# A change to a kernel

A Trainium2 kernel in raw Bass. Each change is traced through the code before it is run; then its result is given, and at the end why.

## The inputs

The reference program's inputs, by name, type and shape:

~~~text
x: float32 [4, 512, 1024]
ctx_4096: float32 [4, 64, 1024]
mask_BxS2_ik0: int32 [4, 64]
L0_xattn_lora_B: float32 [8, 1024, 64]
L0_xattn_router_W: float32 [8, 1024]
L0_xattn_router_b: float32 [8]
L1_xattn_Wq: float32 [1024, 1024]
L1_xattn_bq: float32 [1024]
L1_xattn_Wk: float32 [1024, 1024]
L1_xattn_bk: float32 [1024]
L1_xattn_Wv: float32 [1024, 1024]
L1_xattn_bv: float32 [1024]
L1_xattn_Wo: float32 [1024, 1024]
L1_xattn_bo: float32 [1024]
L1_xattn_ln_g: float32 [1024]
L1_xattn_ln_b: float32 [1024]
~~~

## The kernel

This version passes the check below. Parts that the changes do not touch are left out, as marked.

~~~python
from contextlib import ExitStack
import concourse.bass as bass
from concourse import mybir
F32 = mybir.dt.float32
F32R = mybir.dt.float32r
I32 = mybir.dt.int32
U8 = mybir.dt.uint8
ALU = mybir.AluOpType
ACT = mybir.ActivationFunctionType
AX_X = mybir.AxisListType.X
P = 128
NB = 4
TOK = 512
TT = TOK // P
H = 1024
HALF = H // 2
KC = H // P
NH = 32
HD = H // NH
HPC = P // HD
V = 64
R = 64
NR = 8
RC = NR * R // P
LOG = R + NR
SCALE = float(HD) ** -0.5
LORA_SCALE = 32.0 / R
FAR = 3.0e38
EPS = 1e-5
WARM = 22
U = 256
TU = U // P
UNITS = NB * TOK // U
CHUNKS = UNITS * KC
TILES = NB * TOK // P
GROUPS = 2 * TILES
STEPS = CHUNKS + 22
ACT_HEADS = 4
EXPS = ACT_HEADS + 1
BASE = 6144
AT_W_HI = BASE
AT_W_LO = AT_W_HI + 32768
AT_ACT = AT_W_LO + 32768
AT_B = AT_ACT + 32768
AT_X = AT_B + 32768
AT_U = AT_X + 16384
AT_U_SB = AT_U + 16384
AT_SIGN = AT_U_SB + 4096
AT_FINITE = AT_SIGN + 8192
AT_H_T = AT_FINITE + 1024
AT_HN = AT_H_T + 6144
AT_QS = AT_HN + 4096
AT_STAGE = AT_QS + 8192
AT_A_RHS = AT_STAGE + 16384
AT_BO = AT_A_RHS + 2304
SEQ = ([("K", k) for k in range(5)] + [("B", k) for k in range(RC)] + [("K", k) for k in range(5, KC)]
       + [("V", k) for k in range(KC)] + [("Q", k) for k in (0, 1, 3, 4, 5, 6, 7, 2)])
PLACE = {what: n for n, what in enumerate(SEQ)}
def slot_of(what, k):
    return k if what == "Q" else 5 + (k if what == "K" else KC + k) % 3
def first_phase():
    def split(what, *ks):
        return [("split", PLACE[what, k]) for k in ks]
    def up(i, c):
        return ([("rows", i, c - 1)] if c else []) + [("update", i, c)]
    def query(i, g, *ks):
        return [("query", i, g, k) for k in ks]
    out = [("context_in", 0)] + split("K", 0) + [("context_in", 1)] + split("K", 1) + [("keys", 0)] + split("K", 2)
    out += [("adapter",), ("keys", 1)] + split("K", 3) + [("keys", 2)] + split("K", 4) + [("keys", 3), ("route", 0)]
    out += split("B", 0, 1) + [("keys", 4)] + split("B", 2, 3) + split("K", 5) + [("keys", 5)] + split("K", 6)
    out += [("expand", 0, 0), ("keys", 6)] + split("K", 7) + [("expand", 0, 1), ("keys", 7), ("keys_out",)]
    out += up(0, 0) + split("V", 0) + [("values", 0)] + split("V", 1) + [("mask",), ("values", 1)] + split("V", 2) + up(0, 1)
    out += [("values", 2), ("turn", 0), ("turn", 1)] + split("V", 3) + [("values", 3)] + split("V", 4) + up(0, 2)
    out += [("values", 4), ("turn", 2), ("turn", 3)] + split("V", 5) + up(0, 3) + [("values", 5)] + split("V", 6)
    out += [("values", 6)] + split("V", 7) + up(0, 4) + split("Q", 0) + [("values", 7), ("values_out",)] + split("Q", 1)
    for i in range(NB):
        ks = (0, 1, 3, 4, 5, 6, 7, 2) if i == 0 else range(KC)
        for n, k in enumerate(ks):
            out += query(i, 0, k)
            if i == 0 and n < 6:
                out += split("Q", ks[n + 2])
            if n in (0, 1):
                out += up(i, 5 + n)
            if n == (2 if i == 0 else 3):
                out += up(i, 7)
                if i == NB - 1:
                    return out
            if n == 4:
                out += [("rows", i, 7), ("flush", i)]
            if i in (1, 2) and n >= 4:
                out += [("output_weight", 8 * (i - 1) + 2 * (n - 4) + h) for h in range(2)]
        out += [("query_out", i, 0), ("route", i + 1)]
        for k in range(KC):
            out += query(i, 1, k)
            if k in (1, 2):
                out += [("expand", i + 1, k - 1)]
            if k == 7:
                out += [("query_out", i, 1)]
            if k >= 3:
                out += up(i + 1, k - 3)
def second_phase():
    last = NB - 1
    left = {0: [("query", last, 0, 4), ("rows", last, 7), ("flush", last)], 1: [("query", last, 0, 5)],
            2: [("query", last, 0, 6)], 3: [("query", last, 0, 7), ("query_out", last, 0)]}
    for n in range(8):
        pair, k = n // 4, n % 4
        left[4 + n] = [("pair", pair, 2 * k), ("pair", pair, 2 * k + 1)] + ([("pair_out", pair)] if k == 3 else [])
    out = []
    for s in range(STEPS):
        out += left.get(s, []) + [("step", s)]
    return out
def run(stages):
    for what, *index in first_phase() + [("zero",)] + second_phase():
        if what in stages:
            stages[what](*index)
def live(n, total):
    return 0 <= n < total
def wait(eng, sem, value):
    if value > 0:
        eng.wait_ge(sem, value)
def output_group(s):
    p, c = s // KC, s % KC
    return (4 * (p - 1), c % 2) if c >= 6 else (4 * (p - 2) + 1 + c // 2, c % 2)
def xattn_kernel(nc, xT, ctxT, mask, BT, rWT, rb, WqT, bq, WkT, bk, WvT, bv, WoT, bo, ln_g, ln_b, out):
# ... lines 125 to 128 left out
    h_d = nc.dram_tensor("h_rows", (NB, TOK, H), F32, kind="Internal").ap()
    q_d = nc.dram_tensor("q_cols", (NB, KC, P, 2, TOK), F32, kind="Internal").ap()
    k_d = nc.dram_tensor("keys", (2, NB, P, KC, V), F32, kind="Internal").ap()
    v_d = nc.dram_tensor("values", (2, NB * V, H), F32, kind="Internal").ap()
    o_d = nc.dram_tensor("output_weights", (2, KC, P, H), F32, kind="Internal").ap()
# ... lines 134 to 137 left out
    with ExitStack() as ctx:
        def sb(name, shape, dt=F32):
            return ctx.enter_context(nc.sbuf_tensor(name, shape, dt))
        def at(name, shape, offset, dt=F32):
            return nc.alloc_sbuf_tensor_at(name, shape, dt, offset=offset)
        def sem(name):
            return ctx.enter_context(nc.semaphore(name))
        ident = sb("ident", [P, P])
        bq_c = sb("bq_c", [P, KC])
        bv_c = sb("bv_c", [P, KC])
# ... lines 148 to 175 left out
        x_sb = at("x_sb", [P, KC, TOK], AT_X)
# ... lines 177 to 181 left out
        finite = [at(f"finite{k}", [P, TOK], AT_FINITE + 512 * k, U8) for k in range(2)]
        h_t = [at(f"h_t{k}", [P, TOK], AT_H_T + 2048 * k) for k in range(3)]
# ... lines 184 to 187 left out
        bo_b = at("bo_b", [P, H], AT_BO)
# ... lines 189 to 191 left out
        bk_b = at("bk_b", [P, H], AT_W_HI + 4096)
        kv_sb = [at(f"kv_sb{k}", [P, 2, HALF], (AT_W_HI, AT_W_LO)[k] + 2 * 4096, F32R) for k in range(2)]
        k_rows = at("k_rows", [P, 2, H], AT_QS)
        mask_i = at("mask_i", [P, NB * V], AT_HN, I32)
        wo_raw = [at(f"wo_raw{k}", [P, HALF], AT_STAGE + 2048 * k) for k in range(2)]
        wo_sb = at("wo_sb", [P, 2, HALF], AT_STAGE + 4096, F32R)
        kbd = [at(f"kbd{n}", [P, KC, HPC * V], AT_B + 8192 * k, F32R) for k, n in enumerate(("_hi", "_lo"))]
        vbd = [at(f"vbd{n}", [P, KC, 2, P], AT_B + 16384 + 8192 * k, F32R) for k, n in enumerate(("_hi", "_lo"))]
        ctx_at = (AT_X, AT_ACT)
# ... lines 201 to 213 left out
        ps = ctx.enter_context(nc.psum_tensor("ps", [P, 8, 512], F32))
# ... lines 215 to 225 left out
        small_in, ctx_in, router_in, x_in = sem("small_in"), sem("ctx_in"), sem("router_in"), sem("x_in")
# ... lines 227 to 230 left out
        kvhi_done, kvlo_done = sem("kvhi_done"), sem("kvlo_done")
        kv_stored = [sem(f"kv_stored{k}") for k in range(2)]
        al_mm, route, route_exp = sem("al_mm"), sem("route"), sem("route_exp")
        u_ready, ut_mm, uhi_done, ulo_done = sem("u_ready"), sem("ut_mm"), sem("uhi_done"), sem("ulo_done")
        up_mm, t_ready, f_ready = sem("up_mm"), sem("t_ready"), sem("f_ready")
        sign_step, sign_ready, h_ready = sem("sign_step"), sem("sign_ready"), sem("h_ready")
# ... lines 237 to 239 left out
        block_mm, q_mm, qhi_done, q_copied = sem("block_mm"), sem("q_mm"), sem("qhi_done"), sem("q_copied")
        q_stored = [sem(f"q_stored{k}") for k in range(4)]
        wo_raw_in = [sem(f"wo_raw_in{k}") for k in range(2)]
        wohi_done, wolo_done, wo_stored = sem("wohi_done"), sem("wolo_done"), sem("wo_stored")
        slot_free = sem("slot_free")
        zeroed, gain_in = sem("zeroed"), sem("gain_in")
        k_in = [sem(f"k_in{k}") for k in range(2)]
# ... lines 247 to 260 left out
        ALL = NB * KC
        def split_part(both, n):
            what, k = SEQ[n]
            return both["B"][:, k, :] if what == "B" else both["W"][:, slot_of(what, k), :]
        def tile_at(s, c_tile, shift):
            return 2 * (s // KC - shift) + c_tile
        block = ctx.enter_context(nc.Block())
        @block.sync
        def _(sp):
            def load_weight(n):
                what, k = SEQ[n]
                wait(sp, stage_lo, n - 3)
                sp.dma_start(stage[n % 4][:], w_v[what][k]).then_inc(stage_in[n % 4], 16)
            def load_x(i, c):
                sp.dma_start(x_sb[:, c, :], x_v[i, c]).then_inc(x_in, 16)
            sp.dma_start(ctx_t[:], ctx_v).then_inc(ctx_in, 16)
            for n in range(3):
                load_weight(n)
            sp.dma_start(a_rhs[:, :, R:LOG], rWT.rearrange("(k p) n -> p k n", p=P)).then_inc(router_in, 16)
            sp.dma_start(rb_b[:], rb.unsqueeze(0).to_broadcast([P, NR])).then_inc(router_in, 16)
            load_weight(3)
            for c in range(KC):
                load_x(0, c)
            for dst, src in ((bq_c, bq), (bv_c, bv)):
                sp.dma_start(dst[:], src).then_inc(small_in, 16)
            sp.dma_start(mask_i[:], mask.rearrange("b v -> (b v)").unsqueeze(0).to_broadcast([P, NB * V])).then_inc(small_in, 16)
            sp.dma_start(bo_b[:], bo.unsqueeze(0).to_broadcast([P, H])).then_inc(small_in, 16)
            sp.dma_start(bk_b[:], bk.unsqueeze(0).to_broadcast([P, H])).then_inc(small_in, 16)
            def split(n):
                if n + 4 < len(SEQ):
                    load_weight(n + 4)
            def turn(r):
                t, half = r // 2, r % 2
                sp.wait_ge(kvlo_done, r + 1)
                for l in range(2):
                    rows = kv_sb[r % 2][:, l, :].bitcast(F32).rearrange("p (c b v) -> p c b v", c=KC // 2, b=2)
                    for b in range(2):
                        sp.dma_start(k_d[l, 2 * t + b, :, 4 * half:4 * half + 4, :], rows[:, :, b, :]).then_inc(kv_stored[r % 2], 16)
            def values_out():
                for g in range(4):
                    t, half = g // 2, g % 2
                    sp.wait_ge(kvlo_done, 4 + g + 1)
                    for l in range(2):
                        sp.dma_start(v_d[l, t * P:(t + 1) * P, half * HALF:(half + 1) * HALF],
                                     kv_sb[g % 2][:, l, :].bitcast(F32)).then_inc(kv_stored[g % 2], 16)
            def store_h(m):
                sp.wait_ge(hn_copied, m + 1)
                sp.dma_start(h_cols[m // KC, m % KC], hn_sb[m % 2][:]).then_inc(hn_stored[m % 2], 16)
            def update(i, c):
                if c:
                    store_h(KC * i + c - 1)
                if i + 1 < NB:
                    sp.wait_ge(h_ready, KC * i + c + 1)
                    load_x(i + 1, c)
            def flush(i):
                store_h(KC * i + KC - 1)
            def store_q(n):
                sp.wait_ge(q_copied, n + 1)
                sp.dma_start(q_d[n // KC, n % KC].rearrange("p l t -> p (l t)"),
                             q_sb[n % 4][:].bitcast(F32).rearrange("p l t -> p (l t)")).then_inc(q_stored[n % 4], 16)
            def query_out(i, g):
                for j in range(4):
                    store_q(KC * i + 4 * g + j)
            def pair_out(pair):
                for j in range(2):
                    store_q(ALL - 4 + 2 * pair + j)
            def load_raw(n):
                wait(sp, wolo_done, n - 1)
                sp.dma_start(wo_raw[n % 2][:], w_v["O"][n // 2, :, n % 2 * HALF:(n % 2 + 1) * HALF]).then_inc(wo_raw_in[n % 2], 16)
            def output_weight(n):
                if n == 0:
                    sp.wait_ge(stage_lo, len(SEQ))
                    load_raw(0)
                    load_raw(1)
                sp.wait_ge(wolo_done, n + 1)
                for l in range(2):
                    sp.dma_start(o_d[l, n // 2, :, n % 2 * HALF:(n % 2 + 1) * HALF],
                                 wo_sb[:, l, :].bitcast(F32)).then_inc(wo_stored, 16)
                if n + 2 < 2 * KC:
                    load_raw(n + 2)
                if n == 2 * KC - 1:
                    sp.wait_ge(wo_stored, 32 * 2 * KC)
                    load_output_weight(0)
            def load_output_weight(k):
                for l, dst in enumerate((wo_hi, wo_lo)):
                    sp.dma_start(dst[k][:].bitcast(F32), o_d[l, k]).then_inc(wo_in[k], 16)
            def load_keys(b, half):
                cs = slice(4 * half, 4 * half + 4)
                for l in range(2):
                    for j in range(HPC):
                        rows = slice(HD * j, HD * j + HD)
                        sp.dma_start(kbd[l][rows, cs, V * j:V * j + V].bitcast(F32), k_d[l, b, rows, cs, :]).then_inc(k_in[half], 16)
            def load_values(b, half):
                cs = slice(4 * half, 4 * half + 4)
                for l in range(2):
                    for g in range(2):
                        for s in range(2):
                            sp.dma_start(vbd[l][64 * s:64 * s + 64, cs, g, 64 * g + HD * s:64 * g + HD * s + HD].bitcast(F32),
                                         v_heads[l, b, g, s][:, cs, :]).then_inc(v_in[half], 16)
            def load_q(n):
                u, c = n // KC, n % KC
                a = KC * (u // 2) + c
                wait(sp, s_mm, n - 3)
                sp.wait_ge(q_stored[a % 4], 16 * (a // 4 + 1))
                sp.dma_start(qb[n % 4][:].bitcast(F32), q_d[u // 2, c, :, :, U * (u % 2):U * (u % 2) + U]).then_inc(q_in[n % 4], 16)
            def zero():
                for k in range(2):
                    sp.wait_ge(kv_stored[k], 192)
                sp.wait_ge(zeroed, 2)
                load_keys(0, 0)
                sp.wait_ge(sign_ready, ALL)
                sp.wait_ge(h_ready, ALL)
                load_q(0)
                load_q(1)
            def load_res(n):
                wait(sp, out_stored[n % 4], 16 * (n // 4))
                sp.dma_start(z_sb[n % 4][:], h_tiles[n]).then_inc(res_in[n % 4], 16)
            def store_out(n):
# ... lines 379 to 384 left out
            def step(s):
                c = s % KC
                if live(s + 1, CHUNKS) and s >= 1:
                    load_q(s + 1)
                if s == 1:
                    load_keys(0, 1)
                if s == 2:
                    sp.wait_ge(zeroed, 4)
                    load_values(0, 0)
                    load_values(0, 1)
                if s == 3:
                    sp.wait_ge(hn_copied, ALL)
                    sp.wait_ge(hlo_done, ALL)
                    load_output_weight(1)
                if 8 <= s < 11:
                    for k in (2 * (s - 8), 2 * (s - 8) + 1):
                        sp.wait_ge(slot_free, k + 1)
                        load_output_weight(2 + k)
                if s == 12:
                    sp.wait_ge(q_mm, ALL)
                    for k in range(2):
                        sp.wait_ge(hn_stored[k], 16 * ALL // 2)
                if s == 13:
                    for k in range(2):
                        sp.wait_ge(q_stored[k], 16 * ALL // 4)
                    sp.dma_start(g_b[:], ln_g.unsqueeze(0).to_broadcast([P, H])).then_inc(gain_in, 16)
                    sp.dma_start(lb_b[:], ln_b.unsqueeze(0).to_broadcast([P, H])).then_inc(gain_in, 16)
                b, m = (s + 2) // 16, (s + 2) % 16
                if 1 <= b < NB:
# ... lines 414 to 421 left out
                    if m == 8:
                        sp.wait_ge(pv_mm, 16 * b)
                        load_values(b, 1)
                for at_c, load, n in ((4, True, tile_at(s, 0, 1)), (0, True, tile_at(s, 1, 2)),
                                      (1, False, tile_at(s, 0, 3)), (5, False, tile_at(s, 1, 3))):
                    if c == at_c and live(n, TILES):
                        (load_res if load else store_out)(n)
            run({"split": split, "turn": turn, "values_out": values_out, "update": update, "flush": flush,
                 "query_out": query_out, "pair_out": pair_out, "output_weight": output_weight, "zero": zero, "step": step})
            for k in range(4):
                sp.wait_ge(out_stored[k], 16 * TILES // 4)
        @block.tensor
        def _(pe):
            def three(dst, pairs, first=True, last=True):
                n = len(pairs)
                for j, (lh, ll, rh, rl) in enumerate(pairs):
# ... lines 438 to 455 left out
            def keys(k):
                if k % 4 == 0:
                    pe.wait_ge(ctxlo_done, k // 4 + 1)
                project("K", k).then_inc(k_mm, 1)
            def values(k):
                project("V", k).then_inc(v_mm, 1)
            def turn(r):
                t, half = r // 2, r % 2
                if r == 0:
                    pe.wait_ge(ulo_done, TT)
                pe.wait_ge(k_copied, r + 1)
                wait(pe, kvlo_done, r)
                for j in range(4):
                    cols = slice(half * HALF + j * P, half * HALF + (j + 1) * P)
                    mm = pe.transpose(ps_turn[:, j * P:(j + 1) * P], k_rows[:, t, cols], ident[:])
                mm.then_inc(turn_mm, 1)
            def a_and_logits(i):
                if i == 0:
                    pe.wait_ge(a_step, 3)
                    pe.wait_ge(router_in, 32)
                    pe.wait_ge(ident_ready, 1)
                if i == 1:
                    pe.wait_ge(kvlo_done, 4)
                pe.wait_ge(x_in, 16 * KC * (i + 1))
                wait(pe, ulo_done, TT * i)
                for t in range(TT):
# ... lines 482 to 484 left out
                mm.then_inc(al_mm, 1)
            def expand(i, e):
                for t in (2 * e, 2 * e + 1):
                    pe.wait_ge(u_ready, TT * i + t + 1)
# ... lines 489 to 496 left out
            def update(i, c):
                m = KC * i + c
                if m == 0:
                    pe.wait_ge(stage_lo, PLACE["B", RC - 1] + 1)
                if c == 0:
                    pe.wait_ge(ulo_done, TT * (i + 1))
                wait(pe, t_ready, m - 1)
                cols = slice(c * P, (c + 1) * P)
                three(ps_up[c % 2], [(b_hi[:, j, cols], b_lo[:, j, cols], u_hi[:, j, :], u_lo[:, j, :])
                                     for j in range(RC)]).then_inc(up_mm, 1)
# ... lines 507 to 513 left out
            def query(i, g, k):
                if i == 0 and g == 0:
                    pe.wait_ge(stage_lo, PLACE["Q", k] + 1)
                    first, last = k == 0, k == 2
                else:
                    first, last = k == 0, k == KC - 1
                if g == 0:
                    pe.wait_ge(hlo_done, KC * i + k + 1)
                for j in range(4):
                    if first:
                        if i == 0 and g == 0:
                            pe.wait_ge(kvlo_done, 4 + j + 1)
                        else:
                            pe.wait_ge(q_copied, KC * i + 4 * g + j - 3)
                    cols = slice((4 * g + j) * P, (4 * g + j + 1) * P)
                    mm = three(ps_q[j], [(w_hi[:, k, cols], w_lo[:, k, cols], act_hi[:, k, :], act_lo[:, k, :])],
                               first=first, last=last)
                    if last:
                        mm.then_inc(q_mm, 1)
                if not last:
                    mm.then_inc(block_mm, 1)
# ... lines 535 to 608 left out
        def _(dve):
# ... lines 610 to 620 left out
            def split(n):
                dve.wait_ge(stage_hi, n + 1)
                dve.tensor_tensor(split_part({"B": b_lo, "W": w_lo}, n), stage[n % 4][:],
                                  split_part({"B": b_hi, "W": w_hi}, n), ALU.subtract).then_inc(stage_lo, 1)
            def keys_out():
                dve.wait_ge(small_in, 80)
                dve.wait_ge(k_mm, KC)
                for g in range(4):
                    cols = slice(g % 2 * HALF, (g % 2 + 1) * HALF)
                    dve.tensor_tensor(k_rows[:, g // 2, cols], ps_q[g], bk_b[:, cols], ALU.add).then_inc(k_copied, 1)
            def turn(r):
                dve.wait_ge(kvhi_done, r + 1)
                dve.tensor_tensor(kv_sb[r % 2][:, 1, :], ps_turn, kv_sb[r % 2][:, 0, :], ALU.subtract).then_inc(kvlo_done, 1)
            def values_out():
                for g in range(4):
                    dve.wait_ge(kvhi_done, 4 + g + 1)
                    dve.tensor_tensor(kv_sb[g % 2][:, 1, :], ps_q[g], kv_sb[g % 2][:, 0, :], ALU.subtract).then_inc(kvlo_done, 1)
            def mask_addend():
                flat = mask_f[:].rearrange("p b v -> p (b v)")
                dve.wait_ge(small_in, 80)
                dve.tensor_scalar(flat, mask_i[:], 0.0, None, ALU.not_equal).then_inc(mask_step, 1)
                dve.wait_ge(mask_step, 1)
                dve.tensor_reduce(n_set[:], mask_f[:], AX_X, ALU.add).then_inc(mask_step, 1)
                dve.wait_ge(mask_step, 2)
                dve.reciprocal(n_inv[:], n_set[:]).then_inc(mask_step, 1)
                dve.tensor_scalar(flat, mask_i[:], 0.0, FAR, ALU.is_equal, ALU.mult).then_inc(mask_step, 1)
                dve.wait_ge(mask_step, 4)
                dve.tensor_scalar(n_set[:], n_inv[:], 0.0, None, ALU.mult).then_inc(mask_step, 1)
                dve.wait_ge(mask_step, 5)
                dve.tensor_tensor(mask_f[:], mask_f[:], n_set[:].unsqueeze(2).to_broadcast([P, NB, V]), ALU.add).then_inc(mask_step, 1)
# ... lines 651 to 675 left out
            def h_low(m):
                dve.wait_ge(hhi_done, m + 1)
                dve.tensor_tensor(act_lo[:, m % KC, :], h_t[m % 3][:], act_hi[:, m % KC, :], ALU.subtract).then_inc(hlo_done, 1)
            def copy_h_rows(m):
                c = m % KC
                dve.wait_ge(hn_mm, m + 1)
                wait(dve, hn_stored[m % 2], 16 * (m // 2))
                dve.tensor_tensor(hn_sb[m % 2][:], ps_hn.rearrange("p (t n) -> p t n", t=TT),
                                  bo_b[:, c * P:(c + 1) * P].unsqueeze(1).to_broadcast([P, TT, P]), ALU.add).then_inc(hn_copied, 1)
            def update(i, c):
                m = KC * i + c
                t_c = x_sb[:, c, :]
                dve.wait_ge(up_mm, m + 1)
                dve.scalar_tensor_tensor(t_c, ps_up[c % 2], LORA_SCALE, t_c, ALU.mult, ALU.add).then_inc(t_ready, 1)
                wait(dve, sign_ready, m - 1)
                wait(dve, h_ready, m - 1)
                dve.wait_ge(t_ready, m + 1)
                dve.tensor_scalar(pos[m % 2][:], t_c, 0.0, 1e4, ALU.is_gt, ALU.mult).then_inc(sign_step, 1)
                dve.tensor_scalar(neg[m % 2][:], t_c, 0.0, -1e4, ALU.is_lt, ALU.mult).then_inc(sign_step, 1)
                if c:
                    h_low(m - 1)
                dve.tensor_scalar(finite[m % 2][:], t_c, 0.0, 0.0, ALU.mult, ALU.is_equal).then_inc(f_ready, 1)
                if c:
                    copy_h_rows(m - 1)
                dve.wait_ge(f_ready, m + 1)
                dve.wait_ge(sign_ready, m + 1)
                dve.copy_predicated(h_t[m % 3][:], finite[m % 2][:], t_c).then_inc(h_ready, 1)
            def flush(i):
                h_low(KC * i + KC - 1)
                copy_h_rows(KC * i + KC - 1)
            def q_low(n, bank):
                c = n % KC
                dve.wait_ge(qhi_done, n + 1)
                dve.scalar_tensor_tensor(q_sb[n % 4][:, 1, :], ps_q[bank], bq_c[:, c:c + 1], q_sb[n % 4][:, 0, :],
                                         ALU.add, ALU.subtract).then_inc(q_copied, 1)
            def query_out(i, g):
                for j in range(4):
                    q_low(KC * i + 4 * g + j, j)
            def pair_out(n):
                for j in range(2):
                    q_low(ALL - 4 + 2 * n + j, 2 + j)
            def output_weight(n):
                dve.wait_ge(wohi_done, n + 1)
                dve.tensor_tensor(wo_sb[:, 1, :], wo_raw[n % 2][:], wo_sb[:, 0, :], ALU.subtract).then_inc(wolo_done, 1)
            def scale_and_min(n):
                c = n % KC
                dve.wait_ge(s_mm, n + 1)
                wait(dve, pt_mm, n - 3)
                if n == 0:
                    dve.wait_ge(mask_step, 6)
                dve.scalar_tensor_tensor(s_sb[c % 4][:], ps_s[c % 2].rearrange("p (h v) -> p h v", v=V), -SCALE,
                                         mask_f[:, n // 16, :].unsqueeze(1).to_broadcast([P, TU * HPC, V]),
                                         ALU.mult, ALU.add).then_inc(s_scaled, 1)
                dve.wait_ge(s_scaled, n + 1)
                wait(dve, exp_done, EXPS * (n - 1))
                dve.tensor_reduce(s_min[c % 2][:], s_sb[c % 4][:], AX_X, ALU.min).then_inc(min_done, 1)
# ... lines 732 to 787 left out
                        stage_(n)
            run({"context_in": context_in, "adapter": adapter, "split": split, "keys_out": keys_out, "turn": turn,
                 "values_out": values_out, "mask": mask_addend, "route": router, "expand": expand, "update": update,
                 "flush": flush, "query_out": query_out, "pair_out": pair_out, "output_weight": output_weight, "step": step})
            z = z_sb[3][:, HALF:]
            dve.wait_ge(gain_in, 32)
            dve.wait_ge(norm_done, TILES)
            dve.tensor_tensor(z, z, g_b[:, HALF:], ALU.mult).then_inc(last_half, 1)
            dve.wait_ge(last_half, 1)
            dve.tensor_tensor(z, z, lb_b[:, HALF:], ALU.add).then_inc(last_half, 1)
        @block.scalar
        def _(act):
# ... lines 800 to 804 left out
            def split(n):
                what, k = SEQ[n]
                act.wait_ge(stage_in[n % 4], 16 * (n // 4 + 1))
                if what == "K":
                    wait(act, k_mm, k - 2)
                if what == "V" and k < 3:
                    act.wait_ge(k_mm, KC + k - 2)
                if what == "V" and k >= 3:
                    act.wait_ge(v_mm, k - 2)
                if what == "Q" and k == 1:
                    act.wait_ge(k_copied, 4)
                if what == "Q" and k == 2:
                    for j in range(2):
                        act.wait_ge(kv_stored[j], 192)
                if what == "Q" and k >= 3:
                    act.wait_ge(v_mm, KC)
                act.activation(split_part({"B": b_hi, "W": w_hi}, n), stage[n % 4][:], ACT.Copy).then_inc(stage_hi, 1)
            def turn(r):
                act.wait_ge(turn_mm, r + 1)
                wait(act, kv_stored[r % 2], 64 * (r // 2))
                act.activation(kv_sb[r % 2][:, 0, :], ps_turn, ACT.Copy).then_inc(kvhi_done, 1)
            def values_out():
                act.wait_ge(v_mm, KC)
                for g in range(4):
                    act.wait_ge(kv_stored[g % 2], 128 + 32 * (g // 2))
                    act.activation(kv_sb[g % 2][:, 0, :], ps_q[g], ACT.Copy).then_inc(kvhi_done, 1)
            def router_exp(i):
                act.wait_ge(route, 7 * i + 4)
                act.activation(lg[:], lg[:], ACT.Exp).then_inc(route_exp, 1)
            def expand(i, e):
                wait(act, up_mm, KC * i)
                for t in (2 * e, 2 * e + 1):
                    act.wait_ge(ut_mm, TT * i + t + 1)
                    act.activation(u_hi[:, :, t * P:(t + 1) * P], ps_u[t % 2].rearrange("p (j n) -> p j n", j=RC),
                                   ACT.Copy).then_inc(uhi_done, 1)
            def update(i, c):
                m = KC * i + c
                act.wait_ge(h_ready, m + 1)
                if i >= 1 and c < KC - 1:
                    act.wait_ge(block_mm, 14 * (i - 1) + 7 + c + 1)
                if i >= 1 and c == KC - 1:
                    act.wait_ge(q_mm, KC * i)
                act.activation(act_hi[:, c, :], h_t[m % 3][:], ACT.Copy).then_inc(hhi_done, 1)
            def q_high(n, bank):
                c = n % KC
                act.wait_ge(q_mm, n + 1)
                wait(act, q_stored[n % 4], 16 * (n // 4))
                act.activation(q_sb[n % 4][:, 0, :], ps_q[bank], ACT.Identity, bias=bq_c[:, c:c + 1]).then_inc(qhi_done, 1)
            def query_out(i, g):
                if i == 0 and g == 0:
                    act.wait_ge(small_in, 80)
                for j in range(4):
                    q_high(KC * i + 4 * g + j, j)
            def pair_out(n):
                for j in range(2):
                    q_high(ALL - 4 + 2 * n + j, 2 + j)
            def output_weight(n):
                act.wait_ge(wo_raw_in[n % 2], 16 * (n // 2 + 1))
                wait(act, wo_stored, 32 * n)
                act.activation(wo_sb[:, 0, :], wo_raw[n % 2][:], ACT.Copy).then_inc(wohi_done, 1)
            def exponential(n):
                c = n % KC
                act.wait_ge(min_done, n + 1)
                wait(act, inv_done, n - 1)
                for h in range(ACT_HEADS):
                    act.activation(s_sb[c % 4][:, h, :], s_sb[c % 4][:, h, :], ACT.Exp, bias=s_min[c % 2][:, h:h + 1],
                                   scale=-1.0, accum_out=s_sum[c % 2][:, h:h + 1]).then_inc(exp_done, 1)
                rest = s_sb[c % 4][:, ACT_HEADS:, :]
                act.wait_ge(sub_done, n + 1)
                act.activation(rest, rest, ACT.Exp, scale=-1.0).then_inc(exp_done, 1)
# ... lines 875 to 906 left out
                    if c == at_c and live(n, TILES):
                        stage_(n)
            run({"context_in": context_in, "split": split, "turn": turn, "values_out": values_out, "route": router_exp,
                 "expand": expand, "update": update, "query_out": query_out, "pair_out": pair_out,
                 "output_weight": output_weight, "step": step})
        @block.gpsimd
        def _(pool):
# ... lines 914 to 929 left out
            def update(i, c):
                signs(KC * i + c)
            def zero():
                pool.wait_ge(up_mm, ALL)
                for z in (kbd[0], kbd[1], vbd[0], vbd[1]):
                    pool.memset(z[:].bitcast(F32), 0.0).then_inc(zeroed, 1)
# ... lines 936 to 970 left out
def kernel(x, ctx_4096, mask_BxS2_ik0, L0_xattn_lora_B, L0_xattn_router_W, L0_xattn_router_b, L1_xattn_Wq, L1_xattn_bq,
# ... lines 972 to 978 left out
    def columns(a):
        return lay(np.asarray(a).reshape(KC, P), 1, 0)
# ... lines 981 to 993 left out
    args = [nc.dram_tensor(n, a.shape, mybir.dt.from_np(a.dtype), kind="ExternalInput").ap() for n, a in arrays.items()]
    out = nc.dram_tensor("out", (NB, TOK, H), F32, kind="ExternalOutput").ap()
# ... lines 996 to 999 left out
~~~

## The check

Each version is built for the chip and then run in the instruction-level simulator with its race detector on. The run must end, and the outputs must be finite and agree with the reference within bounds. A version can fail by a data race, a semaphore race, a deadlock, NaN or inf, wrong values, a read of memory that it has not written, or a refusal by the build. The simulator fills memory that was never written with NaN and refuses most reads of bytes that still belong to an earlier tile.

## Change 1, to the kernel above

~~~diff
--- before.py
+++ after.py
@@ -53,58 +53,56 @@
 AT_STAGE = AT_QS + 8192
 AT_A_RHS = AT_STAGE + 16384
 AT_BO = AT_A_RHS + 2304
-SEQ = ([("K", k) for k in range(5)] + [("B", k) for k in range(RC)] + [("K", k) for k in range(5, KC)]
-       + [("V", k) for k in range(KC)] + [("Q", k) for k in (0, 1, 3, 4, 5, 6, 7, 2)])
+AT_WO_SB = AT_BO + 4096
+Q_FIRST = (0, 1, 3, 4, 5, 6, 7, 2)
+SEQ = ([("K", k) for k in range(7)] + [("B", k) for k in range(RC)] + [("K", 7)]
+       + [("V", k) for k in range(KC)] + [("Q", k) for k in Q_FIRST])
 PLACE = {what: n for n, what in enumerate(SEQ)}
 def slot_of(what, k):
     return k if what == "Q" else 5 + (k if what == "K" else KC + k) % 3
 def first_phase():
     def split(what, *ks):
         return [("split", PLACE[what, k]) for k in ks]
-    def up(i, c):
-        return ([("rows", i, c - 1)] if c else []) + [("update", i, c)]
-    def query(i, g, *ks):
-        return [("query", i, g, k) for k in ks]
+    def up(i, c, *between):
+        return ([("rows", i, c - 2)] if c >= 2 else []) + [("update", i, c)] + list(between) + [("select", i, c)]
     out = [("context_in", 0)] + split("K", 0) + [("context_in", 1)] + split("K", 1) + [("keys", 0)] + split("K", 2)
-    out += [("adapter",), ("keys", 1)] + split("K", 3) + [("keys", 2)] + split("K", 4) + [("keys", 3), ("route", 0)]
-    out += split("B", 0, 1) + [("keys", 4)] + split("B", 2, 3) + split("K", 5) + [("keys", 5)] + split("K", 6)
-    out += [("expand", 0, 0), ("keys", 6)] + split("K", 7) + [("expand", 0, 1), ("keys", 7), ("keys_out",)]
-    out += up(0, 0) + split("V", 0) + [("values", 0)] + split("V", 1) + [("mask",), ("values", 1)] + split("V", 2) + up(0, 1)
-    out += [("values", 2), ("turn", 0), ("turn", 1)] + split("V", 3) + [("values", 3)] + split("V", 4) + up(0, 2)
-    out += [("values", 4), ("turn", 2), ("turn", 3)] + split("V", 5) + up(0, 3) + [("values", 5)] + split("V", 6)
-    out += [("values", 6)] + split("V", 7) + up(0, 4) + split("Q", 0) + [("values", 7), ("values_out",)] + split("Q", 1)
+    out += [("adapter",), ("keys", 1)] + split("K", 3) + [("keys", 2)] + split("K", 4) + [("keys", 3)] + split("K", 5, 6)
+    out += split("B", 0, 1) + [("route", 0)] + split("B", 2, 3) + [("keys", 4)] + split("K", 7) + [("keys", 5)]
+    out += [("expand", 0, 0)] + split("V", 0) + [("keys", 6), ("keys", 7), ("keys_out",), ("expand", 0, 1)] + split("V", 1, 2)
+    for c in range(KC):
+        out += [("values", c)]
+        if c == KC - 1:
+            out += [("values_out",)] + split("Q", 3) + up(0, c)
+        else:
+            out += up(0, c, *(split("V", c + 3) if c + 3 < KC else split("Q", c + 3 - KC)))
     for i in range(NB):
-        ks = (0, 1, 3, 4, 5, 6, 7, 2) if i == 0 else range(KC)
-        for n, k in enumerate(ks):
-            out += query(i, 0, k)
-            if i == 0 and n < 6:
-                out += split("Q", ks[n + 2])
-            if n in (0, 1):
-                out += up(i, 5 + n)
-            if n == (2 if i == 0 else 3):
-                out += up(i, 7)
-                if i == NB - 1:
+        for n, k in enumerate(Q_FIRST if i == 0 else range(KC)):
+            out += [("query", i, 0, k)]
+            if i == 0 and n + 3 < KC:
+                out += split("Q", Q_FIRST[n + 3])
+            if n < 2:
+                out += [("rows", i, 6 + n), ("flush", i, 6 + n)]
+                if i == NB - 1 and n == 1:
                     return out
-            if n == 4:
-                out += [("rows", i, 7), ("flush", i)]
-            if i in (1, 2) and n >= 4:
-                out += [("output_weight", 8 * (i - 1) + 2 * (n - 4) + h) for h in range(2)]
-        out += [("query_out", i, 0), ("route", i + 1)]
+            if i == 0 and 1 <= n < 5:
+                out += [("turn", n - 1)]
+            if i == 0 and n == 5:
+                out += [("mask",)]
+            if n == (5 if i == 0 else 2):
+                out += [("route", i + 1)]
+            if n >= 6:
+                out += [("expand", i + 1, n - 6)]
+            if i in (1, 2):
+                out += [("output_weight", KC * (i - 1) + n)]
+        out += [("query_out", i, 0)]
         for k in range(KC):
-            out += query(i, 1, k)
-            if k in (1, 2):
-                out += [("expand", i + 1, k - 1)]
-            if k == 7:
-                out += [("query_out", i, 1)]
-            if k >= 3:
-                out += up(i + 1, k - 3)
+            out += [("query", i, 1, k)] + ([("query_out", i, 1)] if k == KC - 1 else []) + up(i + 1, k)
 def second_phase():
-    last = NB - 1
-    left = {0: [("query", last, 0, 4), ("rows", last, 7), ("flush", last)], 1: [("query", last, 0, 5)],
-            2: [("query", last, 0, 6)], 3: [("query", last, 0, 7), ("query_out", last, 0)]}
+    left = {s: [("query", NB - 1, 0, s + 2)] for s in range(6)}
+    left[5] += [("query_out", NB - 1, 0)]
     for n in range(8):
         pair, k = n // 4, n % 4
-        left[4 + n] = [("pair", pair, 2 * k), ("pair", pair, 2 * k + 1)] + ([("pair_out", pair)] if k == 3 else [])
+        left[6 + n] = [("pair", pair, 2 * k), ("pair", pair, 2 * k + 1)] + ([("pair_out", pair)] if k == 3 else [])
     out = []
     for s in range(STEPS):
         out += left.get(s, []) + [("step", s)]
@@ -194,7 +192,7 @@
         k_rows = at("k_rows", [P, 2, H], AT_QS)
         mask_i = at("mask_i", [P, NB * V], AT_HN, I32)
         wo_raw = [at(f"wo_raw{k}", [P, HALF], AT_STAGE + 2048 * k) for k in range(2)]
-        wo_sb = at("wo_sb", [P, 2, HALF], AT_STAGE + 4096, F32R)
+        wo_sb = [at(f"wo_sb{k}", [P, 2, HALF], (AT_STAGE + 4096, AT_WO_SB)[k], F32R) for k in range(2)]
         kbd = [at(f"kbd{n}", [P, KC, HPC * V], AT_B + 8192 * k, F32R) for k, n in enumerate(("_hi", "_lo"))]
         vbd = [at(f"vbd{n}", [P, KC, 2, P], AT_B + 16384 + 8192 * k, F32R) for k, n in enumerate(("_hi", "_lo"))]
         ctx_at = (AT_X, AT_ACT)
@@ -240,7 +238,8 @@
         block_mm, q_mm, qhi_done, q_copied = sem("block_mm"), sem("q_mm"), sem("qhi_done"), sem("q_copied")
         q_stored = [sem(f"q_stored{k}") for k in range(4)]
         wo_raw_in = [sem(f"wo_raw_in{k}") for k in range(2)]
-        wohi_done, wolo_done, wo_stored = sem("wohi_done"), sem("wolo_done"), sem("wo_stored")
+        wohi_done, wolo_done = sem("wohi_done"), sem("wolo_done")
+        wo_stored = [sem(f"wo_stored{k}") for k in range(2)]
         slot_free = sem("slot_free")
         zeroed, gain_in = sem("zeroed"), sem("gain_in")
         k_in = [sem(f"k_in{k}") for k in range(2)]
@@ -281,17 +280,19 @@
             load_weight(3)
             for c in range(KC):
                 load_x(0, c)
-            for dst, src in ((bq_c, bq), (bv_c, bv)):
-                sp.dma_start(dst[:], src).then_inc(small_in, 16)
-            sp.dma_start(mask_i[:], mask.rearrange("b v -> (b v)").unsqueeze(0).to_broadcast([P, NB * V])).then_inc(small_in, 16)
-            sp.dma_start(bo_b[:], bo.unsqueeze(0).to_broadcast([P, H])).then_inc(small_in, 16)
-            sp.dma_start(bk_b[:], bk.unsqueeze(0).to_broadcast([P, H])).then_inc(small_in, 16)
+            def small(i):
+                if i == 0:
+                    for dst, src in ((bq_c, bq), (bv_c, bv)):
+                        sp.dma_start(dst[:], src).then_inc(small_in, 16)
+                    sp.dma_start(mask_i[:], mask.rearrange("b v -> (b v)").unsqueeze(0).to_broadcast([P, NB * V])).then_inc(small_in, 16)
+                    sp.dma_start(bk_b[:], bk.unsqueeze(0).to_broadcast([P, H])).then_inc(small_in, 16)
+                    sp.dma_start(bo_b[:], bo.unsqueeze(0).to_broadcast([P, H])).then_inc(small_in, 16)
             def split(n):
                 if n + 4 < len(SEQ):
                     load_weight(n + 4)
             def turn(r):
                 t, half = r // 2, r % 2
-                sp.wait_ge(kvlo_done, r + 1)
+                sp.wait_ge(kvlo_done, 4 + r + 1)
                 for l in range(2):
                     rows = kv_sb[r % 2][:, l, :].bitcast(F32).rearrange("p (c b v) -> p c b v", c=KC // 2, b=2)
                     for b in range(2):
@@ -299,7 +300,7 @@
             def values_out():
                 for g in range(4):
                     t, half = g // 2, g % 2
-                    sp.wait_ge(kvlo_done, 4 + g + 1)
+                    sp.wait_ge(kvlo_done, g + 1)
                     for l in range(2):
                         sp.dma_start(v_d[l, t * P:(t + 1) * P, half * HALF:(half + 1) * HALF],
                                      kv_sb[g % 2][:, l, :].bitcast(F32)).then_inc(kv_stored[g % 2], 16)
@@ -307,13 +308,14 @@
                 sp.wait_ge(hn_copied, m + 1)
                 sp.dma_start(h_cols[m // KC, m % KC], hn_sb[m % 2][:]).then_inc(hn_stored[m % 2], 16)
             def update(i, c):
-                if c:
-                    store_h(KC * i + c - 1)
+                if c >= 2:
+                    store_h(KC * i + c - 2)
+            def select(i, c):
                 if i + 1 < NB:
                     sp.wait_ge(h_ready, KC * i + c + 1)
                     load_x(i + 1, c)
-            def flush(i):
-                store_h(KC * i + KC - 1)
+            def flush(i, c):
+                store_h(KC * i + c)
             def store_q(n):
                 sp.wait_ge(q_copied, n + 1)
                 sp.dma_start(q_d[n // KC, n % KC].rearrange("p l t -> p (l t)"),
@@ -335,11 +337,12 @@
                 sp.wait_ge(wolo_done, n + 1)
                 for l in range(2):
                     sp.dma_start(o_d[l, n // 2, :, n % 2 * HALF:(n % 2 + 1) * HALF],
-                                 wo_sb[:, l, :].bitcast(F32)).then_inc(wo_stored, 16)
+                                 wo_sb[n % 2][:, l, :].bitcast(F32)).then_inc(wo_stored[n % 2], 16)
                 if n + 2 < 2 * KC:
                     load_raw(n + 2)
                 if n == 2 * KC - 1:
-                    sp.wait_ge(wo_stored, 32 * 2 * KC)
+                    for k in range(2):
+                        sp.wait_ge(wo_stored[k], 32 * KC)
                     load_output_weight(0)
             def load_output_weight(k):
                 for l, dst in enumerate((wo_hi, wo_lo)):
@@ -366,12 +369,13 @@
             def zero():
                 for k in range(2):
                     sp.wait_ge(kv_stored[k], 192)
-                sp.wait_ge(zeroed, 2)
-                load_keys(0, 0)
                 sp.wait_ge(sign_ready, ALL)
                 sp.wait_ge(h_ready, ALL)
                 load_q(0)
                 load_q(1)
+                sp.wait_ge(zeroed, 2)
+                load_keys(0, 0)
+                load_keys(0, 1)
             def load_res(n):
                 wait(sp, out_stored[n % 4], 16 * (n // 4))
                 sp.dma_start(z_sb[n % 4][:], h_tiles[n]).then_inc(res_in[n % 4], 16)
@@ -386,25 +390,22 @@
                 c = s % KC
                 if live(s + 1, CHUNKS) and s >= 1:
                     load_q(s + 1)
-                if s == 1:
-                    load_keys(0, 1)
-                if s == 2:
+                if s in (1, 2):
                     sp.wait_ge(zeroed, 4)
-                    load_values(0, 0)
-                    load_values(0, 1)
+                    load_values(0, s - 1)
                 if s == 3:
                     sp.wait_ge(hn_copied, ALL)
                     sp.wait_ge(hlo_done, ALL)
                     load_output_weight(1)
-                if 8 <= s < 11:
-                    for k in (2 * (s - 8), 2 * (s - 8) + 1):
+                if 10 <= s < 13:
+                    for k in (2 * (s - 10), 2 * (s - 10) + 1):
                         sp.wait_ge(slot_free, k + 1)
                         load_output_weight(2 + k)
-                if s == 12:
+                if s == 14:
                     sp.wait_ge(q_mm, ALL)
                     for k in range(2):
                         sp.wait_ge(hn_stored[k], 16 * ALL // 2)
-                if s == 13:
+                if s == 15:
                     for k in range(2):
                         sp.wait_ge(q_stored[k], 16 * ALL // 4)
                     sp.dma_start(g_b[:], ln_g.unsqueeze(0).to_broadcast([P, H])).then_inc(gain_in, 16)
@@ -422,12 +423,12 @@
                     if m == 8:
                         sp.wait_ge(pv_mm, 16 * b)
                         load_values(b, 1)
-                for at_c, load, n in ((4, True, tile_at(s, 0, 1)), (0, True, tile_at(s, 1, 2)),
+                for at_c, load, n in ((6, True, tile_at(s, 0, 1)), (0, True, tile_at(s, 1, 2)),
                                       (1, False, tile_at(s, 0, 3)), (5, False, tile_at(s, 1, 3))):
                     if c == at_c and live(n, TILES):
                         (load_res if load else store_out)(n)
-            run({"split": split, "turn": turn, "values_out": values_out, "update": update, "flush": flush,
-                 "query_out": query_out, "pair_out": pair_out, "output_weight": output_weight, "zero": zero, "step": step})
+            run({"split": split, "turn": turn, "values_out": values_out, "route": small, "update": update, "select": select,
+                 "flush": flush, "query_out": query_out, "pair_out": pair_out, "output_weight": output_weight, "zero": zero, "step": step})
             for k in range(4):
                 sp.wait_ge(out_stored[k], 16 * TILES // 4)
         @block.tensor
@@ -464,7 +465,7 @@
                 if r == 0:
                     pe.wait_ge(ulo_done, TT)
                 pe.wait_ge(k_copied, r + 1)
-                wait(pe, kvlo_done, r)
+                pe.wait_ge(kvlo_done, 4 + r)
                 for j in range(4):
                     cols = slice(half * HALF + j * P, half * HALF + (j + 1) * P)
                     mm = pe.transpose(ps_turn[:, j * P:(j + 1) * P], k_rows[:, t, cols], ident[:])
@@ -475,7 +476,7 @@
                     pe.wait_ge(router_in, 32)
                     pe.wait_ge(ident_ready, 1)
                 if i == 1:
-                    pe.wait_ge(kvlo_done, 4)
+                    pe.wait_ge(kvlo_done, 8)
                 pe.wait_ge(x_in, 16 * KC * (i + 1))
                 wait(pe, ulo_done, TT * i)
                 for t in range(TT):
@@ -522,7 +523,7 @@
                 for j in range(4):
                     if first:
                         if i == 0 and g == 0:
-                            pe.wait_ge(kvlo_done, 4 + j + 1)
+                            pe.wait_ge(kvlo_done, j + 1)
                         else:
                             pe.wait_ge(q_copied, KC * i + 4 * g + j - 3)
                     cols = slice((4 * g + j) * P, (4 * g + j + 1) * P)
@@ -629,11 +630,11 @@
                     cols = slice(g % 2 * HALF, (g % 2 + 1) * HALF)
                     dve.tensor_tensor(k_rows[:, g // 2, cols], ps_q[g], bk_b[:, cols], ALU.add).then_inc(k_copied, 1)
             def turn(r):
-                dve.wait_ge(kvhi_done, r + 1)
+                dve.wait_ge(kvhi_done, 4 + r + 1)
                 dve.tensor_tensor(kv_sb[r % 2][:, 1, :], ps_turn, kv_sb[r % 2][:, 0, :], ALU.subtract).then_inc(kvlo_done, 1)
             def values_out():
                 for g in range(4):
-                    dve.wait_ge(kvhi_done, 4 + g + 1)
+                    dve.wait_ge(kvhi_done, g + 1)
                     dve.tensor_tensor(kv_sb[g % 2][:, 1, :], ps_q[g], kv_sb[g % 2][:, 0, :], ALU.subtract).then_inc(kvlo_done, 1)
             def mask_addend():
                 flat = mask_f[:].rearrange("p b v -> p (b v)")
@@ -685,24 +686,27 @@
             def update(i, c):
                 m = KC * i + c
                 t_c = x_sb[:, c, :]
+                if c >= 2:
+                    copy_h_rows(m - 2)
+                if c:
+                    h_low(m - 1)
                 dve.wait_ge(up_mm, m + 1)
                 dve.scalar_tensor_tensor(t_c, ps_up[c % 2], LORA_SCALE, t_c, ALU.mult, ALU.add).then_inc(t_ready, 1)
                 wait(dve, sign_ready, m - 1)
                 wait(dve, h_ready, m - 1)
                 dve.wait_ge(t_ready, m + 1)
+                dve.tensor_scalar(finite[m % 2][:], t_c, 0.0, 0.0, ALU.mult, ALU.is_equal).then_inc(f_ready, 1)
                 dve.tensor_scalar(pos[m % 2][:], t_c, 0.0, 1e4, ALU.is_gt, ALU.mult).then_inc(sign_step, 1)
                 dve.tensor_scalar(neg[m % 2][:], t_c, 0.0, -1e4, ALU.is_lt, ALU.mult).then_inc(sign_step, 1)
-                if c:
-                    h_low(m - 1)
-                dve.tensor_scalar(finite[m % 2][:], t_c, 0.0, 0.0, ALU.mult, ALU.is_equal).then_inc(f_ready, 1)
-                if c:
-                    copy_h_rows(m - 1)
+            def select(i, c):
+                m = KC * i + c
                 dve.wait_ge(f_ready, m + 1)
                 dve.wait_ge(sign_ready, m + 1)
-                dve.copy_predicated(h_t[m % 3][:], finite[m % 2][:], t_c).then_inc(h_ready, 1)
-            def flush(i):
-                h_low(KC * i + KC - 1)
-                copy_h_rows(KC * i + KC - 1)
+                dve.copy_predicated(h_t[m % 3][:], finite[m % 2][:], x_sb[:, c, :]).then_inc(h_ready, 1)
+            def flush(i, c):
+                if c == KC - 2:
+                    h_low(KC * i + KC - 1)
+                copy_h_rows(KC * i + c)
             def q_low(n, bank):
                 c = n % KC
                 dve.wait_ge(qhi_done, n + 1)
@@ -716,7 +720,7 @@
                     q_low(ALL - 4 + 2 * n + j, 2 + j)
             def output_weight(n):
                 dve.wait_ge(wohi_done, n + 1)
-                dve.tensor_tensor(wo_sb[:, 1, :], wo_raw[n % 2][:], wo_sb[:, 0, :], ALU.subtract).then_inc(wolo_done, 1)
+                dve.tensor_tensor(wo_sb[n % 2][:, 1, :], wo_raw[n % 2][:], wo_sb[n % 2][:, 0, :], ALU.subtract).then_inc(wolo_done, 1)
             def scale_and_min(n):
                 c = n % KC
                 dve.wait_ge(s_mm, n + 1)
@@ -788,7 +792,8 @@
                         stage_(n)
             run({"context_in": context_in, "adapter": adapter, "split": split, "keys_out": keys_out, "turn": turn,
                  "values_out": values_out, "mask": mask_addend, "route": router, "expand": expand, "update": update,
-                 "flush": flush, "query_out": query_out, "pair_out": pair_out, "output_weight": output_weight, "step": step})
+                 "select": select, "flush": flush, "query_out": query_out, "pair_out": pair_out, "output_weight": output_weight,
+                 "step": step})
             z = z_sb[3][:, HALF:]
             dve.wait_ge(gain_in, 32)
             dve.wait_ge(norm_done, TILES)
@@ -821,12 +826,12 @@
                 act.activation(split_part({"B": b_hi, "W": w_hi}, n), stage[n % 4][:], ACT.Copy).then_inc(stage_hi, 1)
             def turn(r):
                 act.wait_ge(turn_mm, r + 1)
-                wait(act, kv_stored[r % 2], 64 * (r // 2))
+                act.wait_ge(kv_stored[r % 2], 64 + 64 * (r // 2))
                 act.activation(kv_sb[r % 2][:, 0, :], ps_turn, ACT.Copy).then_inc(kvhi_done, 1)
             def values_out():
                 act.wait_ge(v_mm, KC)
                 for g in range(4):
-                    act.wait_ge(kv_stored[g % 2], 128 + 32 * (g // 2))
+                    wait(act, kv_stored[g % 2], 32 * (g // 2))
                     act.activation(kv_sb[g % 2][:, 0, :], ps_q[g], ACT.Copy).then_inc(kvhi_done, 1)
             def router_exp(i):
                 act.wait_ge(route, 7 * i + 4)
@@ -837,7 +842,7 @@
                     act.wait_ge(ut_mm, TT * i + t + 1)
                     act.activation(u_hi[:, :, t * P:(t + 1) * P], ps_u[t % 2].rearrange("p (j n) -> p j n", j=RC),
                                    ACT.Copy).then_inc(uhi_done, 1)
-            def update(i, c):
+            def select(i, c):
                 m = KC * i + c
                 act.wait_ge(h_ready, m + 1)
                 if i >= 1 and c < KC - 1:
@@ -860,8 +865,8 @@
                     q_high(ALL - 4 + 2 * n + j, 2 + j)
             def output_weight(n):
                 act.wait_ge(wo_raw_in[n % 2], 16 * (n // 2 + 1))
-                wait(act, wo_stored, 32 * n)
-                act.activation(wo_sb[:, 0, :], wo_raw[n % 2][:], ACT.Copy).then_inc(wohi_done, 1)
+                wait(act, wo_stored[n % 2], 32 * (n // 2))
+                act.activation(wo_sb[n % 2][:, 0, :], wo_raw[n % 2][:], ACT.Copy).then_inc(wohi_done, 1)
             def exponential(n):
                 c = n % KC
                 act.wait_ge(min_done, n + 1)
@@ -907,7 +912,7 @@
                     if c == at_c and live(n, TILES):
                         stage_(n)
             run({"context_in": context_in, "split": split, "turn": turn, "values_out": values_out, "route": router_exp,
-                 "expand": expand, "update": update, "query_out": query_out, "pair_out": pair_out,
+                 "expand": expand, "select": select, "query_out": query_out, "pair_out": pair_out,
                  "output_weight": output_weight, "step": step})
         @block.gpsimd
         def _(pool):
~~~

### Trace

1. The hunks in order.
   - SEQ: K7 moves after the four B tiles. AT_WO_SB and Q_FIRST are new.
   - `first_phase`: `up` yields rows c-2, update, splits, select. V moves ahead. The turns, mask and route(1) move into the first query loop.
   - `second_phase`: the left-over queries and pairs shift by two steps.
   - `wo_sb` becomes two buffers, and `wo_stored` becomes two semaphores.
   - SP: the small loads move to `small` under "route". turn and values_out swap their `kvlo_done` offsets. `store_h` is one column later. `zero` and `step` move key, value, weight and residual loads.
   - PE: `kvlo_done` values in turn, `a_and_logits` and query.
   - DVE: `kvhi_done` offsets, update cut into update and select, flush per column, `wo_sb[n % 2]`.
   - ACT: `kv_stored` values in turn and values_out, update renamed select, `wo_stored[n % 2]`.

2. Weight order. The new issue order of splits is K0..K6, B0..B3, K7, V0..V7, Q0, Q1, Q3, then Q4, Q5, Q6, Q7, Q2. It matches SEQ, so `stage_in[n % 4]` and `stage_lo` counts line up. ACT's `wait(act, k_mm, k - 2)`: K5 needs 3 and K6 needs 4, with keys(0..3) issued before; K7 needs 5, with keys(4) before. V0 needs 6 (keys 0..5), and V1 and V2 need 7 and 8, after keys(7). V(c+3) needs `v_mm` c+1, and values(c) precedes it. These close.

3. Small loads. SP issues them at route 0, and DVE `keys_out` waits `small_in` 80, which is five DMAs of 16. All five must land for 80, so one shared semaphore is sound here. `bk_b` lies at AT_W_HI + 4096, which is W slot 1. Q1's split waits `k_copied` 4, so its reader is done.

4. Values first, then turns. In values_out, g = 0 and 1 wait for nothing; g = 2 and 3 wait `kv_stored` 32. SP raises each slot by 2 × 16 = 32 per g, so each slot ends at 64. Turn r waits 64 + 64 * (r // 2), so turns 0 and 1 need 64 and turns 2 and 3 need 128. SP raises 2 × 2 × 16 = 64 per turn. Slot 1 therefore reads 64 after the values, 128 after turn 1, and 192 only after turn 3. `kvlo_done` and `kvhi_done` run 1..4 for values and 5..8 for turns, and every printed wait was moved to match.

5. Which other wait names `kv_stored`? SP's `zero` waits 192 for each slot; that is late and fine. ACT's `split` also does, on lines the diff leaves alone: `if what == "Q" and k == 2:` then `act.wait_ge(kv_stored[j], 192)` for j in 0, 1. The wait has a purpose: `kv_sb` sits at AT_W_HI + 8192 and AT_W_LO + 8192, which is W slot 2, and `slot_of("Q", 2)` is 2.

6. Where does split Q2 now stand relative to turn 3? In the loop for i = 0, each n appends the query, then `split("Q", Q_FIRST[n + 3])` if n + 3 < 8, then later `("turn", n - 1)` for 1 <= n < 5. By hand:
   - n = 0: query k 0, split Q4.
   - n = 1: query k 1, split Q5, turn 0.
   - n = 2: query k 3, split Q6, turn 1.
   - n = 3: query k 4, split Q7, turn 2.
   - n = 4: query k 5, split Q2 (Q_FIRST[7] = 2), turn 3.
   
   So split Q2 precedes turn 3 in the list, and `run` walks that list in order for every engine.

7. Follow ACT at n = 4. Its stream holds the wait for `kv_stored[1]` >= 192 ahead of turn 3's activation into `kv_sb[1]`. Slot 1 has 64 from values g = 1 and 3 and 64 from turn 1, so 128. The missing 64 come only from SP's turn(3), behind `sp.wait_ge(kvlo_done, 8)`. The eighth `kvlo_done` comes from DVE turn(3), behind `kvhi_done` 8, which is ACT's own turn(3) activation, later in ACT's stream. That is a closed cycle: ACT, SP, DVE, ACT.

8. Could another increment break it? `kv_stored` is incremented only in SP's turn and values_out in the printed lines, and slot 0 gets nothing for slot 1. Before the change the turns preceded values_out and Q2, so 192 was reachable before Q2. DVE's split Q2 then also blocks on `stage_hi`. The cycle does not depend on timing.

9. A second concern: mask. `mask_i` is 1024 bytes at AT_HN, and ("mask",) now comes at n = 5, after `copy_h_rows` has run for columns from m = 0 on. AT_HN to AT_QS is 4096 bytes, the size of two [P, TT, P] F32 tiles, which fits `hn_sb`; its definition is left out, so the overlap is only likely. If it holds, the mask would be read from bytes that h rows have overwritten. This comes after step 6 in the list, so it is not reached.

10. Output weights. n runs 0..7 for i = 1 and 8..15 for i = 2. ACT waits `wo_stored[n % 2]` 32 * (n // 2), and SP raises 32 per visit, so the buffer's previous store has landed. The last wait is 32 * 8 per slot, eight visits. `wo_sb1` at AT_BO + 4096 begins after `bo_b` (1024 × 4 bytes) ends. Its space above is small growth.

11. update and select. DVE writes `finite` and `f_ready` before pos and neg, and select waits `f_ready` and `sign_ready` at m + 1. `h_t[m % 3]` at m = 3 rewrites slot 0. `h_low(0)` ran in update(0, 1), and `copy_h_rows(0)` in update(0, 2) waits `hn_mm` 1, so both readers of h_t[0] are past. `signs` and `h_rows` are partly left out. In `zero`, `load_keys` still waits `zeroed` 2, and step 1 waits `zeroed` 4 before values. These close on the printed lines.

12. Weighing. The cycle of step 7 is certain on every schedule and is met in the first query loop, before the mask. The mask overlap is likely but later, and rests on an unseen definition. The left-out PSUM aliases for `ps_turn` and `ps_up` could hide an earlier bank conflict, which leaves a small doubt. The forecast is that ACT stops at split Q2 with `kv_stored[1]` at 128, and the run deadlocks.

Verdict before the run: it deadlocks (chance of passing: 3 in 100).

### Result

The version deadlocked.

~~~text
DeadlockException: Deadlock detected!
simulate(): machine quiescent with 14 timeline(s) still parked — deadlock:
  Core 0: DVE waits for ACT, ACT waits for SP, SP waits for DVE.
  Core 0: DVE is stuck at I-5457 (TensorTensor, kernel.py:624): stage_hi (Sem111) is 27 and must be >= 28. ACT I-7482 (Activation, kernel.py:826) would add 1, but ACT is stuck at it.
  Core 0: ACT is stuck at I-7482 (Activation, kernel.py:826): kv_stored1 (Sem124) is 128 and must be >= 192. SP I-266 (DMACopy, kernel.py:299) would add 16, but SP is stuck at it; 3 more instructions would add to i
~~~

## Trying a fix

Step 7 names this cycle: kv_stored1 (Sem124) stays at 128 against 192 because split Q2 precedes turn 3; the cut message agrees. The turns must precede that iteration's split. Step 9's likely overwrite needs mask_i away from AT_HN; AT_WO_SB is idle until output_weight(1).

~~~diff
--- before.py
+++ after.py
@@ -79,4 +79,6 @@
         for n, k in enumerate(Q_FIRST if i == 0 else range(KC)):
             out += [("query", i, 0, k)]
+            if i == 0 and 1 <= n < 5:
+                out += [("turn", n - 1)]
             if i == 0 and n + 3 < KC:
                 out += split("Q", Q_FIRST[n + 3])
@@ -85,6 +87,4 @@
                 if i == NB - 1 and n == 1:
                     return out
-            if i == 0 and 1 <= n < 5:
-                out += [("turn", n - 1)]
             if i == 0 and n == 5:
                 out += [("mask",)]
@@ -191,5 +191,5 @@
         kv_sb = [at(f"kv_sb{k}", [P, 2, HALF], (AT_W_HI, AT_W_LO)[k] + 2 * 4096, F32R) for k in range(2)]
         k_rows = at("k_rows", [P, 2, H], AT_QS)
-        mask_i = at("mask_i", [P, NB * V], AT_HN, I32)
+        mask_i = at("mask_i", [P, NB * V], AT_WO_SB, I32)
         wo_raw = [at(f"wo_raw{k}", [P, HALF], AT_STAGE + 2048 * k) for k in range(2)]
         wo_sb = [at(f"wo_sb{k}", [P, 2, HALF], (AT_STAGE + 4096, AT_WO_SB)[k], F32R) for k in range(2)]
~~~

At n = 4 turn 3 now precedes split Q2 on every engine, so both slots can reach 64 + 128 = 192. The mask takes 1024 of the 4096 bytes of wo_sb[1], whose first ACT write follows a later h_ready from DVE. No space is added. The left-out PSUM aliases and second-phase stages, which the deadlock hid, remain the main risk. Chance of passing: 77 in 100.

The patched version passed the check.

The run confirms that the reordered list ends with right values; the patched version was not run on a chip. The cause says "The turns must precede that iteration's split", but only turn 3 has to precede its own iteration's split, Q2. Turns 0 to 2 also moved, an order not needed; moving only Q2 later would do. The patch cures the deadlock and keeps the change. Its `mask_i` hunk guesses at the left-out `hn_sb` and is not proven alone.

## Why change 1 failed

The rule comes from the code: `run` gives every engine the same list in order, and an engine held at a wait issues nothing behind it. A wait is met only if enough increments arrive that do not themselves depend on work that its own engine issues later. Before the change all turns and `values_out` came before split Q2, which protected its wait. That wait is still needed, because W slot 2 reuses the bytes of `kv_sb`. On a chip (not run) the same waits could never be met; the Trainium skill's page "Debugging Trainium Hangs" lists unsatisfiable waits as a cause of hangs.

The trace in hindsight. The forecast of a deadlock was right. Steps 6 and 7 decided it.

Step 1 is false in "K7 moves after the four B tiles". K7 already followed them; K5 and K6 moved ahead of B. Step 11 is false in "both readers of h_t[0]": `copy_h_rows` reads `ps_hn`, and the printed readers are `h_low` and ACT's activation.

Step 7's DVE edge, `kvhi_done`, is never reached. DVE stops earlier, at `stage_hi`, as step 8 mentions.

Step 9's overlap rests on the left-out `hn_sb`. It stays likely and unproven: the patched version moves `mask_i` to `AT_WO_SB`, and no run kept the old address with the deadlock gone. The result removes step 12's doubt about an earlier bank conflict stopping the run.

To carry over. When a change reorders one schedule list that all engines follow, recount each untouched wait against the increments that can still arrive in the new order while its engine is held there, including waits in functions that the diff does not alter.
